# A change to a kernel

A Trainium2 kernel in raw Bass. Each change is traced through the code before it is run; then its result is given, and at the end why.

## The inputs

From the reference program:

~~~python
kernel_name = 'mk_early_fusion_d1_tok_img768_r4_2a2ab4'
~~~

The reference program's inputs, by name, type and shape:

~~~text
x: float32 [32, 3, 96, 96]
txt: float32 [32, 128, 192]
L0_tok_ln1_g: float32 [768]
L0_tok_ln1_b: float32 [768]
L0_tok_W_lin: float32 [768, 192]
L0_tok_b_lin: float32 [192]
L0_tok_ln2_g: float32 [192]
L0_tok_ln2_b: float32 [192]
L0_tok_pos_embedding: float32 [1, 37, 192]
L0_tok_cls_token: float32 [1, 1, 192]
L0_attn_Wq: float32 [192, 192]
L0_attn_bq: float32 [192]
L0_attn_Wk: float32 [192, 192]
L0_attn_bk: float32 [192]
L0_attn_Wv: float32 [192, 192]
L0_attn_bv: float32 [192]
L0_ffn_ln1_g: float32 [192]
L0_ffn_ln1_b: float32 [192]
L0_ffn_in_w: float32 [576, 192]
L0_ffn_in_b: float32 [576]
L0_ffn_out_w: float32 [192, 192]
L0_ffn_out_b: float32 [192]
L0_ffn_mlp_w1: float32 [192, 768]
L0_ffn_mlp_b1: float32 [768]
L0_ffn_mlp_w2: float32 [768, 192]
L0_ffn_mlp_b2: float32 [192]
L0_ffn_ln2_g: float32 [192]
L0_ffn_ln2_b: float32 [192]
L0_ffn_gate_w: float32 [4, 192]
L0_ffn_gate_b: float32 [4]
L0_ffn_exp_w1: float32 [4, 192, 768]
L0_ffn_exp_b1: float32 [4, 768]
L0_ffn_exp_w2: float32 [4, 768, 192]
L0_ffn_exp_b2: float32 [4, 192]
~~~

## The kernel

This version passes the check below. Parts that the changes do not touch are left out, as marked.

~~~python
from contextlib import ExitStack
import numpy as np
import concourse.bass as bass
from concourse import mybir
F32 = mybir.dt.float32
F32R = mybir.dt.float32r
ALU = mybir.AluOpType
ACT = mybir.ActivationFunctionType
AX_X = mybir.AxisListType.X
I32 = mybir.dt.int32
P = 128
B = 32
NPATCH = 36
NIMG = NPATCH + 1
NTXT = 128
S = NIMG + NTXT
SE = S + S % 2
D = 192
DA = D + 1
PD = 768
HID = 768
NH = 12
HD = D // NH
NE = 4
NF = NE + 1
PAIRS = B // 2
KP = PD // P
KH = HID // P
KD = (128, 64)
KA = (128, 65)
EPS = 1e-5
TB = 120
TG = 4
GT = TB * TG
GROUPS = B * S // GT
ROWS = B * S
# ... lines 37 to 44 stand in the diff
LIST_ROWS = NE * REGION + GT
BLOCKS = LIST_ROWS // GT
FILL = 3
assert BLOCKS % FILL == 0 and BLOCKS // FILL == PAIRS - 1
# ... lines 49 to 64 left out
        self.sem, self.eng, self.base, self.k = sem, eng, 0, 0
    def at(self, base):
        self.base, self.k = base, 0
    def link(self, ins):
        self.k += 1
        ins.then_inc(self.sem, 1)
        self.eng.wait_ge(self.sem, self.base + self.k)
# ... lines 72 to 74 left out
def build_program(nc, a, out):
    ctx = ExitStack()
    def sem(name):
# ... lines 78 to 84 stand in the diff
    PS = ctx.enter_context(nc.psum_tensor("PS", [P, 8, 512], F32))
    ident = sb(ctx, "ident", [P, P])
# ... lines 87 to 92 left out
    gwf = sb(ctx, "gwf", [P, 2, NE])
    gbb = sb(ctx, "gbb", [P, NE])
    token_id = sb(ctx, "token_id", [TB, GROUPS, TG], I32)
# ... lines 96 to 107 left out
    VL = sb(one, "VL", [P, 3, D])
    MT = sb(one, "MT", [P, 2, D])
    MI = sb(one, "MI", [P, D])
# ... lines 111 to 120 left out
    own = sb(one, "own", [P, 4])
    qb = sb(one, "qb", [P, 6])
    Q = sb(one, "Q", [P, 6, 2 * D])
    K = sb(one, "K", [P, 2, 2, NIMG + S])
    VX = sb(one, "VX", [P, 2, 2, NH, 32])
# ... lines 126 to 145 left out
        at = 0
# ... lines 147 to 157 left out
    H1 = sb(one, "H1", [P, 3, D])
# ... lines 159 to 164 left out
    two = ctx
# ... lines 166 to 175 left out
    b2r = sb(two, "b2r", [P, NF, D], F32R)
# ... lines 177 to 179 left out
    st2 = sb(two, "st2", [TB, TG, 6])
    mv2 = sb(two, "mv2", [TB, TG, 2])
    ve2 = sb(two, "ve2", [TB, TG])
    rs2 = sb(two, "rs2", [TB, TG])
    lg = sb(two, "lg", [TB, TG, NE])
# ... lines 185 to 191 left out
    gex = sb(two, "gex", [TB, TG, NE])
    den = sb(two, "den", [TB, TG])
    flag = sb(two, "flag", [TB, 4])
    nth = sb(two, "nth", [TB, TOPK])
    region = sb(two, "region", [TB, NE])
    carry = sb(two, "carry", [TB, NE])
    pos = sb(two, "pos", [TB, TG, NE])
    pick = sb(two, "pick", [TB, TG, TOPK, NE])
    dest_f = sb(two, "dest_f", [TB, TG, TOPK])
    dest = sb(two, "dest", [TB, 2, TG, TOPK], I32)
# ... lines 202 to 218 left out
    cs = sb(two, "cs", [TB, TILES, TG])
    ids = sb(two, "ids", [TB, TILES, TG], I32)
    XH = sb(two, "XH", [P, 2, GT], F32R)
    XL = sb(two, "XL", [P, 2, GT], F32R)
# ... lines 223 to 235 stand in the diff
    const_in = sem("const_in")
    ident_ready = sem("ident_ready")
# ... lines 238 to 264 left out
    h1_stored = sem("h1_stored")
# ... lines 266 to 293 left out
    raw_in = [sem(f"raw_in{f}") for f in range(NF)]
# ... lines 295 to 297 left out
    w2hi_ready = sem("w2hi_ready")
    w2lo_ready = sem("w2lo_ready")
# ... lines 300 to 306 stand in the diff
    zfT_ps = sem("zfT_ps")
    zf_ready = sem("zf_ready")
    gate_ps = sem("gate_ps")
    ldiff_ready = sem("ldiff_ready")
    lexp_ready = sem("lexp_ready")
    sel_ready = sem("sel_ready")
# ... lines 313 to 319 stand in the diff
    hid_ready = sem("hid_ready")
    down_ps = sem("down_ps")
    down_read = sem("down_read")
# ... lines 323 to 330 stand in the diff
    w1_in = [sem("w1_in0"), sem("w1_in1")]
# ... lines 332 to 336 left out
    def probT_views(g):
# ... lines 338 to 340 left out
        dst = PT[:, 3 * r + c, :, :]
        if t < 2:
# ... lines 343 to 348 stand in the diff
    NCONST = 4
    NVEC = 14
    def bc(ap, n):
        return ap.rearrange("(o d) -> o d", o=1).to_broadcast([n, ap.shape[-1]])
    @block.sync
    def _(sp):
        sp.wait_ge(zeroed, 1)
        def load_patches(i):
            for b in range(2):
                sp.dma_start(XP[64 * b + 1:64 * b + NIMG, :],
                             a["patches"][bass.ds(2 * i + b, 1)].rearrange("o n d -> (o n) d")).then_inc(patches_in, 16)
        def load_text(i):
            sp.dma_start(H[:, 0:2, :], a["txt"][bass.ds(2 * i, 2)].rearrange("b p d -> p b d")).then_inc(txt_in, 16)
# ... lines 362 to 367 left out
        def store_tile(i, src, dst, done):
            sp.dma_start(dst[bass.ds(2 * i, 2), NIMG:S, :].rearrange("b p d -> p b d"), src[:, 0:2, :]).then_inc(done, 16)
            for b in range(2):
                sp.dma_start(dst[bass.ds(2 * i + b, 1), 0:NIMG, :].rearrange("o n d -> (o n) d"),
                             src[64 * b:64 * b + NIMG, 2, :]).then_inc(done, 16)
        def next_patches(i):
            sp.wait_ge(xn_ready, i)
# ... lines 375 to 381 stand in the diff
            sp.wait_ge(x1_ready, i + 1)
            store_tile(i, X1, x1d, x1_stored)
# ... lines 384 to 390 left out
        def load_raw(f):
            s = raw_in[f]
            w1 = a["mlp_w1"] if f == 0 else a["exp_w1"][f - 1]
            w2 = a["mlp_w2"] if f == 0 else a["exp_w2"][f - 1]
            sp.dma_start(rw1[:, f, 0, :], w1[0:P, :]).then_inc(s, 16)
            for r in range(2):
                sp.dma_start(rw1[64 * r:64 * r + 64, f, 1, :], w1[P:D, :]).then_inc(s, 16)
            sp.dma_start(rw2[:, f, :, :], w2.rearrange("(k p) d -> p k d", p=P)).then_inc(s, 16)
# ... lines 399 to 412 left out
        def fill(n):
            for k in range(FILL):
                to = listd[bass.ds(n * FILL * GT + k * GT, GT), :].rearrange("(a p) c -> p a c", p=TB)
                sp.dma_start(to, empty[:, :, :]).then_inc(filled, 16)
        sp.wait_ge(empty_ready, 3)
        sp.dma_start(out[ROWS:ROWS + GT, :].rearrange("(a p) d -> p a d", p=TB), empty[:, :, 0:D]).then_inc(filled, 16)
# ... lines 419 to 427 left out
        x1_store(PAIRS - 4)
        h1_store(PAIRS - 2, True)
# ... lines 430 to 436 stand in the diff
        sp.wait_ge(x1_stored, (PAIRS - 3) * 48 + 1)
        for n in range(XBUF):
            load_x(n)
        x1_store(PAIRS - 3)
# ... lines 441 to 465 stand in the diff
                         w1d[bass.ds(e, 1)].rearrange("o p h -> (o p) h")).then_inc(w1_in[at], 16)
        def load_tile(i, at):
            start = sp.value_load(plan[0:1, 1, i:i + 1], min_val=0, max_val=LIST_ROWS - GT)
# ... lines 469 to 484 stand in the diff
            sp.wait_ge(actT_ps, GROUPS + i - 1)
            sp.wait_ge(meta_ready, i - 1)
            load_tile(i, i % 2)
            sp.wait_ge(up_ps, (GROUPS + i - 1) * KH)
            load_w1(i, i % 2)
        for w in range(2):
            sp.wait_ge(added[w], 16 * TG * ((TILES + 1 - w) // 2))
        assert nvec[0] == NVEC, nvec
    @block.gpsimd
    def _(pool):
# ... lines 495 to 507 left out
        nc.gpsimd.memset(PX[:, :, :, S:NTXT + 64], 0.0).then_inc(pool_step, 1)
# ... lines 509 to 512 left out
        for half in range(2):
            own = VX[64 * half:64 * half + NIMG, 1, :, :, HD:HD + 1].rearrange("p b (g s r) e -> p (b g) s r e", s=2, r=2)
# ... lines 515 to 519 left out
        nc.gpsimd.iota(empty[:, :, D + NE].bitcast(I32), [[TB, TG]], base=ROWS, channel_multiplier=1).then_inc(empty_ready, 1)
        nc.gpsimd.iota(token_id[:, :, :], [[GT, GROUPS], [TB, TG]], base=0, channel_multiplier=1).then_inc(empty_ready, 1)
# ... lines 522 to 551 left out
        pool.wait_ge(x1_ready, PAIRS)
# ... lines 553 to 562 left out
        nc.gpsimd.memset(ZF[64:P, 1, :], 0.0).then_inc(pool_step, 1)
        pool.wait_ge(pool_step, 10)
        for e in range(NE):
            nc.gpsimd.memset(region[:, e:e + 1], float(e * REGION))
            nc.gpsimd.memset(carry[:, e:e + 1], float(e * REGION))
            nc.gpsimd.memset(expert_no[:, e:e + 1], float(e))
        for k in range(TOPK):
# ... lines 570 to 611 stand in the diff
        def copy(dst, src, scale=1.0):
            return nc.scalar.activation(dst, src, ACT.Copy, scale=scale)
# ... lines 614 to 619 left out
        def transposed(dst, bank, rows, ready):
            copy(dst[:, 0, :, :], PS[:, bank, 0:2 * D].rearrange("p (b c) -> p b c", b=2))
            copy(dst[0:rows, 1, :, :], PS[0:rows, bank + 1, 0:2 * D].rearrange("p (b c) -> p b c", b=2)).then_inc(ready, 1)
        def exps(i, u):
# ... lines 624 to 626 left out
            for c in range(3):
                for r in range(2):
                    to = r * (NTXT + 64)
# ... lines 630 to 643 left out
        def lin_y(j):
            for m in range(2):
                act.wait_ge(lin_y_ps, j * 2 + m + 1)
                copy(YB[0:KA[m], m, :, :], PS[0:KA[m], 6 + m, 0:2 * S].rearrange("p (b q) -> p b q", b=2)).then_inc(lin_y_ready, 1)
        def lin_v(j):
            act.wait_ge(lin_v_ps, j + 1)
            copy(VL[:, 0:2, :], PS[:, 6, 0:2 * D].rearrange("p (b d) -> p b d", b=2))
            copy(VL[:, 2, :], PS[:, 7, 0:D]).then_inc(lin_v_ready, 1)
        def lin_m(j):
# ... lines 653 to 655 left out
            copy(MI[:, 0:S], PS[:, 7, 0:S]).then_inc(lin_m_ready, 1)
# ... lines 657 to 660 left out
        def queries(j):
            for m, vs in ((0, (0, 2)), (0, (1, 3)), (2, (4,)), (2, (5,))):
# ... lines 663 to 665 left out
                for v in vs:
                    to = Q[:, v, :].rearrange("p (b q) -> p b q", b=2)[:, :, 0:S]
# ... lines 668 to 671 left out
        def contextsT(i, b):
# ... lines 673 to 675 left out
            copy(CT[:, 0:2, 2 * P + 64 * b:2 * P + 64 * b + NIMG], src[:, :, P:S]).then_inc(ctxT_ready, 1)
        def w1_high(f):
            if f == 0:
                act.wait_ge(v_ready, PAIRS)
                act.wait_ge(ub_ready, PAIRS)
# ... lines 681 to 739 left out
        act.wait_ge(x1_ready, PAIRS)
# ... lines 741 to 746 left out
        def gate_input(n):
            act.wait_ge(zfT_ps, n + 1)
            for k in range(2):
                last = scaled(k, ZF[0:KD[k], k, :])
            last.then_inc(zf_ready, 1)
        def row_high(i):
            at = xbuf(i)
            act.wait_ge(actT_ps, GROUPS + i + 1)
            act.wait_ge(actT_ready, GROUPS + i)
# ... lines 756 to 759 left out
        def gelu(base, m, bias):
            act.wait_ge(up_ps, base + m + 1)
            act.wait_ge(hid_ready, base + m + 1)
            nc.scalar.activation(GF[:, m % 3, :], PS[:, 2 + m % 2, 0:GT], ACT.Gelu, bias=bias, scale=1.0).then_inc(gelu_ready, 1)
        def mlp_gelus(n, ms):
            for m in ms:
                gelu(n * KH, m, b1c[:, 0, m:m + 1])
                act.wait_ge(gelu_ready, n * KH + m + 1 + 2)
# ... lines 768 to 779 stand in the diff
                    w2_high(f)
        for n in range(GROUPS):
            step(n, n % 2)
        def turn(i):
            base = (GROUPS + i + 1) * KH
            if i + 1 in (0, EARLY):
                act.wait_ge(plan_ready, 1 if i < 0 else 2)
            e = act.value_load(plan[0:1, 0, i + 1:i + 2], min_val=0, max_val=NE - 1)
            for m in range(KH):
                gelu(base, m, b1c[:, bass.ds(e + 1, 1), m:m + 1].rearrange("p a b -> p (a b)"))
                if m == KH // 2 - 1 and i < 0:
                    row_high(i + 2)
                if m == KH // 2 - 1 and i == 0:
                    gate_input(GROUPS - 1)
            if i >= 0 and i + 2 < TILES:
                row_high(i + 2)
# ... lines 796 to 798 left out
    def _(dve):
        steps = Steps(dve_step, dve)
        tt, ts, cp = nc.vector.tensor_tensor, nc.vector.tensor_scalar, nc.vector.tensor_copy
# ... lines 802 to 808 left out
        cp(fb_rep[0:64, 1, :], fb[0:64, 1:2].to_broadcast([64, P])).then_inc(setup_dve, 1)
# ... lines 810 to 813 left out
        tt(vb[:, :], vb[:, :], PS[:, 4, 0:D], ALU.add).then_inc(setup_dve, 1)
# ... lines 815 to 827 left out
        nc.vector.memset(mx[:, 0, 0:1], 0.0).then_inc(h1_stored, 1)
# ... lines 829 to 831 left out
        def stats(j, k, src, n, wide=False):
# ... lines 833 to 838 left out
            ts(ve[:, k - 1, 0:n], mv[:, k - 1, 0:n, 1], EPS, None, ALU.add).then_inc(var_ready[k - 1], 1)
# ... lines 840 to 861 left out
        def lin_out(j):
            dve.wait_ge(lin_ps, j + 1)
            dve.wait_ge(h1_stored, j * 48 + 1)
            tt(H1[:, 0:2, :], PS[:, 6:8, 0:D], H[:, 0:2, :], ALU.add)
            for b in range(2):
                rows = slice(64 * b, 64 * b + 64)
# ... lines 868 to 871 left out
        def u_stats(j, first):
            if not first:
                dve.wait_ge(ub_ready, j)
            normed(j, 4, lambda t: H1[:, t, :], lambda t: U[:, t, :], 3).then_inc(u_ready, 1)
            dve.wait_ge(u_ready, j + 1)
            stats(j, 5, lambda t: U[:, t, :], 3)
        def z_low(j):
            dve.wait_ge(zT_high, j + 1)
            tt(ZL[:, :], PS[:, 6, 0:2 * D], ZH[:, :].bitcast(F32), ALU.subtract)
            tt(ZS[64:P, :], PS[0:64, 7, 0:2 * D], ZS[0:64, :].bitcast(F32), ALU.subtract).then_inc(zT_ready, 1)
# ... lines 882 to 895 left out
        def probsT(i, *gs):
            for g in gs:
                dve.wait_ge(probT_ps, i * 18 + g + 1)
                cp(*probT_views(g)).then_inc(probT_dve_ready, 1)
        def keys(j, m):
            dve.wait_ge(qk_ps, j * 3 + (0, 3, 2)[m])
            def part(src, to, at, key, n):
# ... lines 903 to 917 left out
        def contexts(i):
            for t in range(3):
# ... lines 920 to 922 left out
                tt(CN[:, t, :].rearrange("p (h e) -> p h e", h=NH), src[:, :, 0:HD],
                   rec[:, t, :].unsqueeze(2).to_broadcast([P, NH, HD]), ALU.mult).then_inc(ctx_ready, 1)
        def normedT(i):
            dve.wait_ge(cnT_ps, i + 1)
            cp(CNT[:, 0, :], PS[:, 0, 0:3 * P])
            cp(CNT[:, 1, :], PS[:, 1, 0:3 * P]).then_inc(cnT_ready, 1)
        def x1_out(i):
# ... lines 930 to 933 left out
            tt(X1[:, 2, :], PS[:, 4, 0:D], UB[:, 2, :], ALU.add).then_inc(x1_ready, 1)
        def w1_low(f):
            dve.wait_ge(w1hi_ready, f + 1)
            for k in range(2):
                last = tt(w1_parts(f)[:, 2 * k + 1, :], rw1[:, f, k, :], w1_parts(f)[:, 2 * k, :].bitcast(F32), ALU.subtract)
            last.then_inc(w1lo_ready, 1)
        def w2_low(f):
            dve.wait_ge(w2hi_ready, f + 1)
            tt(w2r[:, f, :, D:2 * D], rw2[:, f, :, :], w2r[:, f, :, 0:D].bitcast(F32), ALU.subtract).then_inc(w2lo_ready, 1)
# ... lines 943 to 1004 left out
        before = steps.base + steps.k
# ... lines 1006 to 1014 left out
        def token_low(n, at):
            dve.wait_ge(actT_hi, n + 1)
            tt(XL[:, at, :], PS[:, 0, 0:GT], XH[:, at, :].bitcast(F32), ALU.subtract)
            tt(XS[64:P, at, :], PS[0:64, 1, 0:GT], XS[0:64, at, :].bitcast(F32), ALU.subtract).then_inc(actT_ready, 1)
        nc.vector.memset(mx[:, 0, 0:1], 0.0).then_inc(hid_ready, 3)
        nc.vector.memset(mx[:, 0, 1:2], 0.0).then_inc(gelu_ready, 2)
        nc.vector.memset(mx[:, 0, 2:3], 0.0).then_inc(down_read, 4)
        cp(pad[:, :], ident[:, 0:1]).then_inc(phase_done, 1)
# ... lines 1023 to 1033 left out
        def row_low(i):
# ... lines 1035 to 1037 left out
            tt(XS[64:P, at, :], ZF[0:64, 1, :], XS[0:64, at, :].bitcast(F32), ALU.subtract).then_inc(actT_ready, 1)
        def mlp_hidden(n, ms):
            for m in ms:
                dve.wait_ge(high_ready, n * KH + m + 1)
                tt(GL[0][:, m, :], GF[:, m % 3, :], GH[0][:, m, :].bitcast(F32), ALU.subtract).then_inc(hid_ready, 1)
        def row_hidden(i, at, ms):
            base = (GROUPS + i) * KH
            for m in ms:
                dve.wait_ge(gelu_ready, base + m + 1 + 2)
                steps.link(cp(GH[at][:, m, :], GF[:, m % 3, :]))
                tt(GL[at][:, m, :], GF[:, m % 3, :], GH[at][:, m, :].bitcast(F32), ALU.subtract).then_inc(hid_ready, 1)
# ... lines 1049 to 1064 stand in the diff
            for t in range(TG):
                last = nc.vector.bn_aggr(mv2[:, t, :], st2[:, t, :])
# ... lines 1067 to 1083 stand in the diff
            lj = lg[:, :, :].unsqueeze(2).to_broadcast([TB, TG, NE, NE])
            le = lg[:, :, :].unsqueeze(3).to_broadcast([TB, TG, NE, NE])
            tt(gtm[:, :, :, :], lj, le, ALU.is_gt)
            steps.link(tt(eqm[:, :, :, :], lj, le, ALU.is_equal))
            steps.link(tt(eqm[:, :, :, :], eqm[:, :, :, :],
                          tri[0:TB, :, :].unsqueeze(1).to_broadcast([TB, TG, NE, NE]), ALU.mult))
            steps.link(tt(gtm[:, :, :, :], gtm[:, :, :, :], eqm[:, :, :, :], ALU.add))
            steps.link(nc.vector.tensor_reduce(rank[:, :, :], gtm[:, :, :, :], AX_X, ALU.add))
            ts(sel[:, :], rank[:, :, :].rearrange("p t e -> p (t e)"), float(TOPK), None, ALU.is_lt).then_inc(sel_ready, 1)
# ... lines 1093 to 1111 stand in the diff
            cp(dest[:, at, :, :], dest_f[:, :, :]).then_inc(dest_ready, 1)
        def row_meta(i, at, q):
            dve.wait_ge(rows_in[at], 16 * q + 16)
            steps.link(tt(cs4[:, :, :], RT[:, at, :, D:D + NE], one_hot[:, i, :].unsqueeze(1).to_broadcast([TB, TG, NE]), ALU.mult))
            nc.vector.tensor_reduce(cs[:, i, :], cs4[:, :, :], AX_X, ALU.add)
            cp(ids[:, i, :], RT[:, at, :, D + NE].bitcast(I32)).then_inc(meta_ready, 1)
# ... lines 1118 to 1124 left out
        def assign(lo, n):
# ... lines 1126 to 1135 left out
            ts(plan[:, 1, lo:lo + n], tile_start[:, 0:n], float(LIST_ROWS - GT), None, ALU.min).then_inc(plan_ready, 1)
        def plan_early():
            tiles_of_lists(ALU.is_ge, 1)
            steps.link(nc.vector.tensor_reduce(full[:, :], ntile_gt[:, :, :], AX_X, ALU.add))
            running_sum(full)
            steps.link(ts(ntile[:, :], ahead[:, :], -1.0, None, ALU.mult))
            steps.link(ts(taken[:, :], ntile[:, :], float(EARLY), 0.0, ALU.add, ALU.max))
            tt(taken[:, :], taken[:, :], full[:, :], ALU.min)
            assign(0, EARLY)
        def plan_late():
            tiles_of_lists(ALU.is_gt, 0)
            steps.link(nc.vector.tensor_reduce(ntile[:, :], ntile_gt[:, :, :], AX_X, ALU.add))
            steps.link(tt(full[:, :], ntile[:, :], taken[:, :], ALU.subtract))
            running_sum(full)
            steps.link(tt(ntile[:, :], taken[:, :], ahead[:, :], ALU.subtract))
            assign(EARLY, TILES - EARLY)
        def step(n):
# ... lines 1153 to 1186 stand in the diff
            at, q = i % 2, i // 2
            dve.wait_ge(meta_ready, i + 1)
            if q > 0:
                dve.wait_ge(added[at], 16 * TG * q)
            for t in ts_of:
                dve.wait_ge(down_ps, (GROUPS + i) * TG + t + 1)
                w = cs[:, i, t:t + 1]
                steps.link(ts(YO[:, at, t, :], PS[0:TB, 4 + t, 0:D], w, None, ALU.mult))
                stt(YO[:, at, t, :], PS[0:TB, 4 + t, D:2 * D], w, YO[:, at, t, :], ALU.mult, ALU.add).then_inc(down_read, 1)
                dve.wait_ge(down_read, (GROUPS + i + 1) * TG + t + 1)
                cp(flag[:, t:t + 1], ident[0:TB, 0:1]).then_inc(y_ready, 1)
        def rows_next(i):
            if i < TILES:
                row_low(i)
                row_meta(i, i % 2, i // 2)
# ... lines 1202 to 1238 stand in the diff
    def _(pe):
        def mm(o, l, r, start=True, stop=True):
            return nc.tensor.matmul(o, l, r, start=start, stop=stop)
        def tr(o, x, rows=P):
            return nc.tensor.transpose(o, x, ident[0:rows, 0:rows])
# ... lines 1244 to 1275 left out
        def scores(i, u, first=False):
# ... lines 1277 to 1286 left out
            for c in range(3):
                for half in range(2):
                    rows = slice(64 * half, 64 * half + 64)
# ... lines 1290 to 1329 left out
        def lin_y(j):
            pe.wait_ge(xaT_ready, j + 1)
            for m in range(2):
                for k in range(2):
                    last = mm(PS[0:KA[m], 6 + m, 0:2 * S].rearrange("p (b q) -> p b q", b=2), AT[0:KA[k], k, P * m:P * m + KA[m]],
                              XAT[0:KA[k], k, :, 0:S], k == 0, k == 1)
                last.then_inc(lin_y_ps, 1)
        def lin_v(j):
            pe.wait_ge(lin_y_ready, j * 2 + 1)
            for b in range(2):
# ... lines 1340 to 1347 stand in the diff
            pe.wait_ge(lin_v_ready, j + 1)
            for b in range(2):
# ... lines 1350 to 1367 stand in the diff
            if patch:
                pe.wait_ge(xnT_ready, j + 2)
            transpose_set(Z, 6, KD, zT_ps)
        def split_product(o, ws, cols, weights_stay, first_of=None):
            zh, zl, zs = (cols(t) for t in (ZH, ZL, ZS))
            parts = ((ws[:, 0], zh), (ws[:, 1], zh), (ws[:, 0], zl), (ws[:, 2], zs), (ws[:, 3], zs))
# ... lines 1374 to 1494 left out
        def transpose_group(x, ps):
            for t in range(TG):
                for k in range(2):
                    last = tr(PS[0:KD[k], k, TB * t:TB * t + TB], x[:, t, P * k:P * k + KD[k]], TB)
            last.then_inc(ps, 1)
        def tokens_in(n):
            pe.wait_ge(x_in[n % XBUF], 16 * (n // XBUF) + 16)
            transpose_group(X[:, n % XBUF, :, :], actT_ps)
# ... lines 1503 to 1513 stand in the diff
                mm(o, w(0, m), xl, False, False)
                mm(o, w(1, m), xh, False, False)
                mm(o, w(2, m), xs, False, False)
                mm(o, w(3, m), xs, False, True).then_inc(up_ps, 1)
# ... lines 1518 to 1573 stand in the diff
        pe.wait_ge(w1lo_ready, 1)
        for n in range(GROUPS):
            step(n, n % 2)
        def turn(i):
            at, last = i % 2, GROUPS - 1
            if i + 1 < TILES:
# ... lines 1580 to 1590 stand in the diff
                    pe.wait_ge(plan_ready, 2)
                if i == 0:
                    pe.wait_ge(plan_ready, 1)
                    pe.wait_ge(w2lo_ready, NF)
# ... lines 1595 to 1612 stand in the diff
_RENAMED = {
    "txt": "txt", "lnp_g": "L0_tok_ln1_g", "lnp_b": "L0_tok_ln1_b", "W_lin": "L0_tok_W_lin", "b_lin": "L0_tok_b_lin",
    "ln2_g": "L0_tok_ln2_g", "ln2_b": "L0_tok_ln2_b", "pos": "L0_tok_pos_embedding", "cls": "L0_tok_cls_token",
# ... lines 1616 to 1622 left out
def attention_constants(np_, v):
# ... lines 1624 to 1634 left out
    for k in range(2):
        rows, n = slice(128 * k, 128 * k + KD[k]), KD[k]
# ... lines 1637 to 1639 left out
        for at in range(0, 128, n):
            to = slice(at, at + n)
# ... lines 1642 to 1674 left out
~~~

## The check

Each version is built for the chip and then run in the instruction-level simulator with its race detector on. The run must end, and the outputs must be finite and agree with the reference within bounds. A version can fail by a data race, a semaphore race, a deadlock, NaN or inf, wrong values, a read of memory that it has not written, or a refusal by the build. The simulator fills memory that was never written with NaN and refuses most reads of bytes that still belong to an earlier tile. The race detector takes semaphore waits and drains, with what follows from them, as order. Queue order serves between TensorE's matmuls and transposes, except in the row-tile case below; on another engine it does not order a compute instruction's write after an earlier compute instruction's read, whatever the distance. It also counts as data races, when nothing orders them, two engines on one PSUM bank and 32-partition quadrant, reads included; two matmuls from different row tiles of one tiling mode into one bank and quadrant; and two Pool instructions in which different Q7 cores both read or both write the same 16 partitions, the cores being counted from each operand's start partition. A wait on an engine's compute instruction covers its earlier compute instructions. Most reads of SBUF or PSUM bytes last written under another tensor's name are refused, padding included.

## Change 1, to the kernel above

~~~diff
--- before.py
+++ after.py
@@ -37,8 +37,9 @@
 assert GROUPS * GT == ROWS
 TOPK = 2
 RC = D + NE + 1
-XBUF = 3
-EARLY_GROUPS = GROUPS - 4
+XBUF = 4
+RBUF = 3
+EARLY_GROUPS = GROUPS - 5
 EARLY = -(-(EARLY_GROUPS * GT * TOPK - NE * (GT - 1)) // GT)
 TILES = (ROWS * TOPK) // GT + NE - 1
 REGION = ROWS
@@ -78,7 +79,7 @@
         return ctx.enter_context(nc.semaphore(name))
     def sb(stack, name, shape, dt=F32):
         return stack.enter_context(nc.sbuf_tensor(name, shape, dt))
-    h1d = nc.dram_tensor("h1_scratch", [B, S, D], F32, kind="Internal").ap()
+    h1_out = out[0:ROWS, :].rearrange("(b s) d -> b s d", s=S)
     x1d = nc.dram_tensor("x1_scratch", [B, S, D], F32, kind="Internal").ap()
     listd = nc.dram_tensor("expert_rows", [LIST_ROWS, RC], F32, kind="Internal").ap()
     w1d = nc.dram_tensor("expert_w1_parts", [NE, P, 4 * HID], F32, kind="Internal").ap()
@@ -223,13 +224,15 @@
     XS = sb(two, "XS", [P, 2, GT], F32R)
     ZF = sb(two, "ZF", [P, 2, GT])
     earlier_f = ZF[0:TB, 0, 0:TB]
-    HH = sb(two, "HH", [TB, TG, D])
-    X2 = sb(two, "X2", [TB, TG, D])
+    R0 = sb(two, "R0", [TB, TG, RC])
+    sb(two, "spare_two", [P, 2 * TG * D - TG * RC - 480])
     X = sb(two, "X", [TB, XBUF, TG, D])
     GF = sb(two, "GF", [P, 3, GT])
     GH0 = sb(two, "GH0", [P, KH, GT], F32R)
     GL0 = sb(two, "GL0", [P, KH, GT], F32R)
-    R = sb(two, "R", [TB, 2, TG, RC])
+    R1 = sb(two, "R1", [TB, TG, RC])
+    R2 = sb(two, "R2", [TB, TG, RC])
+    R = (R0, R1, R2)
     GH1 = sb(two, "GH1", [P, KH, GT], F32R)
     GL1 = sb(two, "GL1", [P, KH, GT], F32R)
     GH, GL = (GH0, GH1), (GL0, GL1)
@@ -300,7 +303,6 @@
     empty_ready = sem("empty_ready")
     filled = sem("filled")
     x_in = [sem(f"x_in{b}") for b in range(XBUF)]
-    hh_in = sem("hh_in")
     actT_ps = sem("actT_ps")
     actT_hi = sem("actT_hi")
     actT_ready = sem("actT_ready")
@@ -313,7 +315,7 @@
     prefix_ps = sem("prefix_ps")
     prefix_read_done = sem("prefix_read_done")
     dest_ready = sem("dest_ready")
-    scattered = [sem("scattered0"), sem("scattered1")]
+    scattered = [sem(f"scattered{b}") for b in range(RBUF)]
     up_ps = sem("up_ps")
     gelu_ready = sem("gelu_ready")
     high_ready = sem("high_ready")
@@ -323,8 +325,7 @@
     var2_ready = sem("var2_ready")
     rstd2_ready = sem("rstd2_ready")
     z2_ready = sem("z2_ready")
-    acc_init = sem("acc_init")
-    base_stored = sem("base_stored")
+    base_stored = [sem(f"base_stored{b}") for b in range(XBUF)]
     plan_ready = sem("plan_ready")
     rows_in = [sem("rows_in0"), sem("rows_in1")]
     w1_stored = sem("w1_stored")
@@ -343,6 +344,10 @@
             return dst[:, :, D * t:D * t + P], src.rearrange("p (h q) -> p h q", h=3)
         return dst.rearrange("p h (b q) -> p h b q", b=2)[:, :, :, P:D], src.rearrange("p (h b q) -> p h b q", h=3, b=2)
     HALF = (range(KH // 2), range(KH // 2, KH))
+    GATE_AT = 2 * D
+    PREFIX_AT = GATE_AT + TG * NE
+    def prefix_bank(n):
+        return 4 if n < GROUPS - 2 else 7
     def xbuf(i):
         return (i + 1) % 2
     block = ctx.enter_context(nc.Block())
@@ -375,7 +380,7 @@
             load_patches(i)
         def h1_store(i, more):
             sp.wait_ge(h1_ready, i + 1)
-            store_tile(i, H1, h1d, h1_stored)
+            store_tile(i, H1, h1_out, h1_stored)
             if more:
                 load_text(i + 1)
         def x1_store(i):
@@ -430,7 +435,7 @@
         fill(PAIRS - 3)
         def rows(t, n):
             return t[bass.ds(n * GT, GT), :].rearrange("(a p) d -> p a d", p=TB)
-        x1_rows, h1_rows = (t.rearrange("b s d -> (b s) d") for t in (x1d, h1d))
+        x1_rows = x1d.rearrange("b s d -> (b s) d")
         def load_x(n):
             sp.dma_start(X[:, n % XBUF, :, :], rows(x1_rows, n)).then_inc(x_in[n % XBUF], 16)
         assert XBUF * GT <= (PAIRS - 3) * 2 * S
@@ -441,25 +446,14 @@
         h1_store(PAIRS - 1, False)
         x1_store(PAIRS - 2)
         x1_store(PAIRS - 1)
-        sp.wait_ge(h1_stored, PAIRS * 48 + 1)
         sp.wait_ge(x1_stored, PAIRS * 48 + 1)
-        def load_hh(n):
-            sp.dma_start(HH[:, :, :], rows(h1_rows, n)).then_inc(hh_in, 16)
-        def step(n):
-            if n + XBUF < GROUPS:
-                sp.wait_ge(var2_ready, n + 1)
-                load_x(n + XBUF)
-            sp.wait_ge(acc_init, n + 1)
-            sp.dma_start(rows(out, n), HH[:, :, :]).then_inc(base_stored, 16)
-            sp.wait_ge(base_stored, 16 * n + 16)
-            if n + 1 < GROUPS:
-                load_hh(n + 1)
-        load_hh(0)
         for f in range(1, NF):
             sp.wait_ge(w1lo_ready, f + 1)
             sp.dma_start(w1d[f - 1], w1_parts(f).rearrange("p a h -> p (a h)").bitcast(F32)).then_inc(w1_stored, 16)
-        for n in range(GROUPS - 2):
-            step(n)
+        for n in range(XBUF, GROUPS):
+            sp.wait_ge(z2_ready, n - XBUF + 1)
+            sp.wait_ge(base_stored[n % XBUF], 16 * (n // XBUF))
+            load_x(n)
         def load_w1(i, at):
             e = sp.value_load(plan[0:1, 0, i:i + 1], min_val=0, max_val=NE - 1)
             sp.dma_start(w1r[:, 1 + at, :, :].rearrange("p a h -> p (a h)").bitcast(F32),
@@ -469,16 +463,14 @@
             sp.dma_start(RT[:, at, :, :], listd[bass.ds(start, GT), :].rearrange("(a p) c -> p a c", p=TB)).then_inc(rows_in[at], 16)
         def lists_ready(groups, plans):
             sp.wait_ge(plan_ready, plans)
-            for w in range(2):
-                sp.wait_ge(scattered[w], 16 * TG * TOPK * ((groups + 1 - w) // 2))
+            for w in range(RBUF):
+                sp.wait_ge(scattered[w], 16 * TG * TOPK * ((groups + RBUF - 1 - w) // RBUF))
         sp.wait_ge(w1_stored, 16 * NE)
         sp.wait_ge(filled, FILLED)
         lists_ready(EARLY_GROUPS, 1)
         for i in range(2):
             load_tile(i, i)
             load_w1(i, i)
-        for n in range(GROUPS - 2, GROUPS):
-            step(n)
         for i in range(2, TILES):
             if i == EARLY:
                 lists_ready(GROUPS, 2)
@@ -570,42 +562,60 @@
             last = nc.gpsimd.memset(nth[:, k:k + 1], float(k))
         nc.gpsimd.iota(plan[:, 0, :], [[1, TILES]], base=0, channel_multiplier=0)
         nc.gpsimd.iota(plan[:, 1, :], [[GT, TILES]], base=0, channel_multiplier=0).then_inc(pool_step, 1)
-        def acc(n):
-            pool.wait_ge(hh_in, n * 16 + 16)
-            nc.gpsimd.tensor_tensor(HH[:, :, :], X2[:, :, :], HH[:, :, :], ALU.add).then_inc(acc_init, 1)
+        def rows_to_out(n):
+            nc.gpsimd.dma_start(out[n * GT:n * GT + GT, :].rearrange("(a p) d -> p a d", p=TB), X[:, n % XBUF, :, :],
+                                accum_op=ALU.add).then_inc(base_stored[n % XBUF], 16)
         def lexp(n):
             pool.wait_ge(ldiff_ready, n + 1)
             nc.gpsimd.tensor_tensor(lex[:, :, :], euler[:, :, :], ldf[:, :, :], ALU.pow).then_inc(lexp_ready, 1)
-        def scatter(n, at):
-            pool.wait_ge(dest_ready, n + 1)
-            for t in range(TG):
-                for k in range(TOPK):
-                    nc.gpsimd.indirect_dma_start(
-                        listd[:, :], bass.IndirectOffsetOnAxis(ap=dest[:, at, t, k:k + 1], axis=0), R[:, at, t, :], None,
-                        bounds_check=NE * REGION - 1, oob_is_err=False).then_inc(scattered[at], 16)
-        def routed(n):
+        def scatter(n, parts=range(TG * TOPK)):
+            for part in parts:
+                t, k = part // TOPK, part % TOPK
+                if part == 0:
+                    pool.wait_ge(dest_ready, n + 1)
+                nc.gpsimd.indirect_dma_start(
+                    listd[:, :], bass.IndirectOffsetOnAxis(ap=dest[:, n % 2, t, k:k + 1], axis=0), R[n % RBUF][:, t, :], None,
+                    bounds_check=NE * REGION - 1, oob_is_err=False).then_inc(scattered[n % RBUF], 16)
+        def rstd2(n):
             pool.wait_ge(var2_ready, n + 1)
             nc.gpsimd.tensor_tensor(rs2[:, :], ve2[:, :], eps_half[0:TB, 0:TG], ALU.pow).then_inc(rstd2_ready, 1)
-            acc(n)
+        def step(n):
             if n > 0:
-                scatter(n - 1, (n - 1) % 2)
-            lexp(n)
+                rstd2(n - 1)
+                rows_to_out(n - 1)
+            if n > 2:
+                scatter(n - 3, range(4, 6))
+            if n > 1:
+                lexp(n - 2)
+            if n > 2:
+                scatter(n - 3, range(6, 8))
+            if n > 1:
+                scatter(n - 2, range(0, 4))
         pool.wait_ge(filled, FILLED)
+        pool.wait_ge(h1_stored, PAIRS * 48 + 1)
         for n in range(GROUPS):
-            routed(n)
+            step(n)
+        rstd2(GROUPS - 1)
+        rows_to_out(GROUPS - 1)
+        scatter(GROUPS - 3, range(4, 8))
+        lexp(GROUPS - 2)
         def add_tile(i):
             for t in range(TG):
                 pool.wait_ge(y_ready, i * TG + t + 1)
                 if i == 0 and t == 0:
-                    pool.wait_ge(base_stored, 16 * GROUPS)
+                    for b in range(XBUF):
+                        pool.wait_ge(base_stored[b], 16 * ((GROUPS + XBUF - 1 - b) // XBUF))
                 if i > 0 and t == 0:
                     pool.wait_ge(added[(i - 1) % 2], 16 * TG * ((i - 1) // 2 + 1))
                 nc.gpsimd.indirect_dma_start(
                     out[:, :], bass.IndirectOffsetOnAxis(ap=ids[:, i, t:t + 1], axis=0), YO[:, i % 2, t, :], None,
                     bounds_check=ROWS + GT - 1, oob_is_err=True, compute_op=ALU.add).then_inc(added[i % 2], 16)
         add_tile(0)
-        scatter(GROUPS - 1, (GROUPS - 1) % 2)
-        for i in range(1, TILES):
+        scatter(GROUPS - 2)
+        lexp(GROUPS - 1)
+        add_tile(1)
+        scatter(GROUPS - 1)
+        for i in range(2, TILES):
             add_tile(i)
     @block.scalar
     def _(act):
@@ -768,12 +778,12 @@
                 copy(GH[0][:, m, :], GF[:, m % 3, :]).then_inc(high_ready, 1)
         def step(n, at):
             mlp_gelus(n, range(KH))
-            if n > 0:
-                gate_input(n - 1)
             if n + 1 < GROUPS:
                 token_high(n + 1, 1 - at)
             else:
                 row_high(0)
+            if n > 0:
+                gate_input(n - 1)
             if n == 0:
                 w1_high(NF - 1)
                 for f in range(1, NF):
@@ -1049,16 +1059,16 @@
         def mlp_sum(n):
             for t in range(TG):
                 dve.wait_ge(down_ps, n * TG + t + 1)
-            if n > 0:
-                dve.wait_ge(acc_init, n)
-            else:
+            if n == 0:
                 dve.wait_ge(x1_stored, PAIRS * 48 + 1)
-            steps.link(tt(X2[:, :, :], PS[0:TB, 4:8, 0:D], X[:, n % XBUF, :, :], ALU.add))
-            steps.link(tt(X2[:, :, :], PS[0:TB, 4:8, D:2 * D], X2[:, :, :], ALU.add))
-            cp(flag[:, 0:1], X2[:, 0, 0:1]).then_inc(down_read, 4)
-        def mlp_stats(ts):
+                dve.wait_ge(h1_stored, PAIRS * 48 + 1)
+            x = X[:, n % XBUF, :, :]
+            steps.link(tt(x, PS[0:TB, 4:8, 0:D], x, ALU.add))
+            steps.link(tt(x, PS[0:TB, 4:8, D:2 * D], x, ALU.add))
+            cp(flag[:, 0:1], X[:, n % XBUF, 0, 0:1]).then_inc(down_read, 4)
+        def mlp_stats(n, ts):
             for t in ts:
-                last = nc.vector.bn_stats(st2[:, t, :], X2[:, t, :])
+                last = nc.vector.bn_stats(st2[:, t, :], X[:, n % XBUF, t, :])
             steps.link(last)
         def mlp_moments():
             nc.vector.memset(pad[:, 0:1], 0.0)
@@ -1067,17 +1077,17 @@
             steps.link(last)
             ts(ve2[:, :], mv2[:, :, 1], EPS, None, ALU.add).then_inc(var2_ready, 1)
         def x2_normed(n):
-            at, q = n % 2, n // 2
+            to, q = R[n % RBUF], n // RBUF
             dve.wait_ge(rstd2_ready, n + 1)
             if q > 0:
-                dve.wait_ge(scattered[at], 16 * TG * TOPK * q)
+                dve.wait_ge(scattered[n % RBUF], 16 * TG * TOPK * q)
             for t in range(TG):
-                last = ts(R[:, at, t, 0:D], X2[:, t, :], mv2[:, t, 0:1], rs2[:, t:t + 1], ALU.subtract, ALU.mult)
+                last = ts(to[:, t, 0:D], X[:, n % XBUF, t, :], mv2[:, t, 0:1], rs2[:, t:t + 1], ALU.subtract, ALU.mult)
             last.then_inc(z2_ready, 1)
-            cp(R[:, at, :, D + NE].bitcast(I32), token_id[:, n, :])
+            cp(to[:, :, D + NE].bitcast(I32), token_id[:, n, :])
         def routing(n):
             dve.wait_ge(gate_ps, n + 1)
-            steps.link(tt(lg[:, :, :], PS[0:TB, 2, GT:GT + TG * NE].rearrange("p (t e) -> p t e", t=TG),
+            steps.link(tt(lg[:, :, :], PS[0:TB, 7, GATE_AT:GATE_AT + TG * NE].rearrange("p (t e) -> p t e", t=TG),
                           gbb[0:TB, :].unsqueeze(1).to_broadcast([TB, TG, NE]), ALU.add))
             steps.link(nc.vector.tensor_reduce(top[:, :], lg[:, :, :], AX_X, ALU.max))
             tt(ldf[:, :, :], lg[:, :, :], top[:, :].unsqueeze(2).to_broadcast([TB, TG, NE]), ALU.subtract).then_inc(ldiff_ready, 1)
@@ -1093,19 +1103,21 @@
             tt(pick[:, :, :, :], rank[:, :, :].unsqueeze(2).to_broadcast([TB, TG, TOPK, NE]),
                nth[:, :].unsqueeze(1).unsqueeze(3).to_broadcast([TB, TG, TOPK, NE]), ALU.is_equal)
         def weights(n):
-            at = n % 2
             dve.wait_ge(lexp_ready, n + 1)
             steps.link(stt(gex[:, :, :], rank[:, :, :], float(TOPK), lex[:, :, :], ALU.is_lt, ALU.mult))
             steps.link(nc.vector.tensor_reduce(den[:, :], gex[:, :, :], AX_X, ALU.add))
             steps.link(nc.vector.reciprocal(den[:, :], den[:, :]))
-            tt(R[:, at, :, D:D + NE], gex[:, :, :], den[:, :].unsqueeze(2).to_broadcast([TB, TG, NE]), ALU.mult)
+            tt(R[n % RBUF][:, :, D:D + NE], gex[:, :, :], den[:, :].unsqueeze(2).to_broadcast([TB, TG, NE]), ALU.mult)
         def prefix_read(n):
             dve.wait_ge(prefix_ps, n + 1)
-            steps.link(tt(pos[:, :, :], PS[0:TB, 3, GT:GT + TG * NE].rearrange("p (t e) -> p t e", t=TG),
+            o = PS[0:TB, prefix_bank(n), PREFIX_AT:PREFIX_AT + TG * NE + NE]
+            steps.link(tt(pos[:, :, :], o[:, 0:TG * NE].rearrange("p (t e) -> p t e", t=TG),
                           carry[:, :].unsqueeze(1).to_broadcast([TB, TG, NE]), ALU.add))
-            tt(carry[:, :], carry[:, :], PS[0:TB, 3, GT + TG * NE:GT + TG * NE + NE], ALU.add).then_inc(prefix_read_done, 1)
+            tt(carry[:, :], carry[:, :], o[:, TG * NE:TG * NE + NE], ALU.add).then_inc(prefix_read_done, 1)
         def positions(n):
             at = n % 2
+            if n > 1:
+                dve.wait_ge(scattered[(n - 2) % RBUF], 16 * TG * TOPK * ((n - 2) // RBUF + 1))
             steps.link(tt(pick[:, :, :, :], pick[:, :, :, :],
                           pos[:, :, :].unsqueeze(2).to_broadcast([TB, TG, TOPK, NE]), ALU.mult))
             steps.link(nc.vector.tensor_reduce(dest_f[:, :, :], pick[:, :, :, :], AX_X, ALU.add))
@@ -1153,34 +1165,33 @@
             later = n > 0
             if later:
                 mlp_sum(n - 1)
-                mlp_stats((0, 1))
+                mlp_stats(n - 1, (0, 1))
             mlp_hidden(n, (0,))
             if later:
-                mlp_stats((2, 3))
+                mlp_stats(n - 1, (2, 3))
             mlp_hidden(n, (1,))
             if later:
                 mlp_moments()
-            mlp_hidden(n, range(2, KH))
+            mlp_hidden(n, (2, 3))
             if later:
                 x2_normed(n - 1)
-            else:
-                w1_low(NF - 1)
-            if n > 1:
-                weights(n - 2)
-                positions(n - 2)
-            if n - 2 == EARLY_GROUPS - 1:
-                plan_early()
-            if 1 <= n < NF:
-                w2_low(n)
-            if later:
-                routing(n - 1)
+            mlp_hidden(n, (4, 5))
             if n + 1 < GROUPS:
                 token_low(n + 1, (n + 1) % 2)
             else:
                 row_low(0)
                 row_meta(0, 0, 0)
-            if later:
-                prefix_read(n - 1)
+            if n == 0:
+                w1_low(NF - 1)
+            if 1 <= n < NF:
+                w2_low(n)
+            if n - 3 == EARLY_GROUPS - 1:
+                plan_early()
+            if n > 1:
+                routing(n - 2)
+                weights(n - 2)
+                prefix_read(n - 2)
+                positions(n - 2)
         for n in range(GROUPS):
             step(n)
         def row_out(i, ts_of):
@@ -1202,37 +1213,33 @@
         def turn_before_first():
             n = GROUPS - 1
             mlp_sum(n)
-            mlp_stats((0, 1))
+            mlp_stats(n, (0, 1))
             row_hidden(0, 0, (0,))
-            mlp_stats((2, 3))
+            mlp_stats(n, (2, 3))
             row_hidden(0, 0, (1,))
             mlp_moments()
             row_hidden(0, 0, (2, 3))
             rows_next(1)
             row_hidden(0, 0, (4, 5))
             x2_normed(n)
-            weights(n - 1)
-            positions(n - 1)
-        def first_turn():
-            n = GROUPS - 1
-            row_hidden(1, 1, range(KH))
-            routing(n)
-            row_out(0, (0, 1))
-            rows_next(2)
-            prefix_read(n)
-            row_out(0, (2, 3))
-            weights(n)
-            positions(n)
+            routing(n - 1)
         def turn(i):
+            n = GROUPS - 2 + i
             if i + 1 < TILES:
                 row_hidden(i + 1, (i + 1) % 2, range(KH))
             row_out(i, (0, 1))
             rows_next(i + 2)
             row_out(i, (2, 3))
-            if i == 1:
+            if i < 2:
+                weights(n)
+                prefix_read(n)
+                positions(n)
+            if i == 0:
+                routing(n + 1)
+            if i == 2:
                 plan_late()
         turn_before_first()
-        first_turn()
+        turn(0)
         for i in range(1, TILES):
             turn(i)
     @block.tensor
@@ -1340,8 +1347,8 @@
                 for k in range(2):
                     mm(PS[:, 6, b * D:(b + 1) * D], XAT[0:KA[k], k, b, 0:P], wva[0:KA[k], k, :], k == 0, k == 1)
             pe.wait_ge(lin_y_ready, j * 2 + 2)
-            for b in range(2):
-                for k in range(2):
+            for k in range(2):
+                for b in range(2):
                     last = mm(PS[64 * b:64 * b + 64, 7, 0:D], XAT[0:KA[k], k, b, P:D], wva[0:KA[k], k, :], k == 0, k == 1)
             last.then_inc(lin_v_ps, 1)
         def lin_m(j):
@@ -1350,18 +1357,24 @@
                 for k in range(2):
                     last = mm(PS[:, 6, b * S:(b + 1) * S], XAT[0:KA[k], k, b, 0:P], YB[0:KA[k], k, b, :], k == 0, k == 1)
             last.then_inc(lin_m_ps, 1)
-            for b in range(2):
-                for k in range(2):
+            for k in range(2):
+                for b in range(2):
                     last = mm(PS[64 * b:64 * b + 64, 7, 0:S], XAT[0:KA[k], k, b, P:D], YB[0:KA[k], k, b, :], k == 0, k == 1)
             last.then_inc(lin_m_ps, 1)
         def lin_tokens(j, b):
             if b == 0:
                 pe.wait_ge(lin_m_ready, j + 1)
-            image = slice(64 * b, 64 * b + NIMG)
-            for o, q in ((PS[:, 6 + b, 0:D], slice(0, P)), (PS[64 * b:64 * b + 64, 6 + b, D:2 * D], slice(P, D))):
-                mm(o, MT[:, b, q], VL[:, b, :], True, False)
-                last = mm(o, MI[image, q], VL[image, 2, :], False, True)
+            o, q = PS[:, 6 + b, 0:D], slice(0, P)
+            mm(o, MT[:, b, q], VL[:, b, :], True, False)
+            mm(o, MI[64 * b:64 * b + NIMG, q], VL[64 * b:64 * b + NIMG, 2, :], False, True)
             if b == 1:
+                q = slice(P, D)
+                image_out = [PS[64 * c:64 * c + 64, 6 + c, D:2 * D] for c in range(2)]
+                for c in range(2):
+                    mm(image_out[c], MT[:, c, q], VL[:, c, :], True, False)
+                for c in range(2):
+                    own = slice(64 * c, 64 * c + NIMG)
+                    last = mm(image_out[c], MI[own, q], VL[own, 2, :], False, True)
                 last.then_inc(lin_ps, 1)
         def z_T(j, patch):
             pe.wait_ge(z_ready, j + 1)
@@ -1503,11 +1516,9 @@
         def rows_T(i):
             pe.wait_ge(rows_in[i % 2], 16 * (i // 2) + 16)
             transpose_group(RT[:, i % 2, :, :], actT_ps)
-        def up(s, at, w, ms, routed=0):
+        def up(s, at, w, ms):
             xh, xl, xs = XH[:, at, :], XL[:, at, :], XS[:, at, :]
             for m in ms:
-                if routed and m < 2:
-                    pe.wait_ge((ldiff_ready, prefix_read_done)[m], routed)
                 o = PS[:, 2 + m % 2, 0:GT]
                 pe.wait_ge(gelu_ready, s * KH + m + 1)
                 mm(o, w(0, m), xh, True, False)
@@ -1518,56 +1529,63 @@
         def down(s, gh, gl, w, bias, ts):
             for t in ts:
                 bank = PS[0:TB, 4 + t, :]
-                if t == 0:
-                    pe.wait_ge(hid_ready, s * KH + KH + 3)
                 pe.wait_ge(down_read, s * TG + t + 1)
                 for k in range(KH):
+                    if t == 0:
+                        pe.wait_ge(hid_ready, s * KH + k + 1 + 3)
                     mm(bank[:, 0:2 * D], gh[:, k, TB * t:TB * t + TB], w(k, 2 * D), k == 0, False)
                     mm(bank[:, 0:D], gl[:, k, TB * t:TB * t + TB], w(k, D), False, False)
                 mm(bank[:, 0:D], ones[:, :], bias, False, True).then_inc(down_ps, 1)
         def gate(n, s):
             pe.wait_ge(zf_ready, n + 1)
-            pe.wait_ge(gelu_ready, s * KH + KH - 1 + 2)
+            pe.wait_ge(down_read, s * TG + 3 + 1)
+            if n > 0:
+                pe.wait_ge(ldiff_ready, n)
             for t in range(TG):
+                o = PS[0:TB, 7, GATE_AT + NE * t:GATE_AT + NE * t + NE]
                 for k in range(2):
-                    last = mm(PS[0:TB, 2, GT + NE * t:GT + NE * t + NE], ZF[:, k, TB * t:TB * t + TB], gwf[:, k, :], k == 0, k == 1)
+                    last = mm(o, ZF[:, k, TB * t:TB * t + TB], gwf[:, k, :], k == 0, k == 1)
             last.then_inc(gate_ps, 1)
         def prefix(n, s):
             pe.wait_ge(sel_ready, n + 1)
-            pe.wait_ge(gelu_ready, s * KH + KH + 2)
-            o, w = PS[0:TB, 3, GT:GT + TG * NE], TG * NE
+            pe.wait_ge(down_read, s * TG + 3 + 1)
+            if n > 0:
+                pe.wait_ge(prefix_read_done, n)
+            o, w = PS[0:TB, prefix_bank(n), PREFIX_AT:PREFIX_AT + TG * NE], TG * NE
             mm(o, earlier[:, :], sel[:, :], True, False)
             for d in range(1, TG):
                 mm(o[:, NE * d:w], ones[0:TB, :], sel[:, 0:w - NE * d], False, d == TG - 1)
-            o = PS[0:TB, 3, GT + w:GT + w + NE]
+            o = PS[0:TB, prefix_bank(n), PREFIX_AT + w:PREFIX_AT + w + NE]
             for t in range(TG):
                 last = mm(o, ones[0:TB, :], sel[:, NE * t:NE * t + NE], t == 0, t == TG - 1)
             last.then_inc(prefix_ps, 1)
         mlp_w1 = lambda part, m: w1r[:, 0, part, P * m:P * m + P]
         mlp_w2 = lambda k, n: w2r[:, 0, k, 0:n]
-        def gated_T(n, at):
+        def gated_T(n):
             pe.wait_ge(z2_ready, n + 1)
-            transpose_group(R[:, at, :, :], zfT_ps)
+            pe.wait_ge(actT_ready, n + 3)
+            transpose_group(R[n % RBUF], zfT_ps)
         def step(n, at):
             later = n > 0
             pe.wait_ge(actT_ready, n + 1)
-            up(n, at, mlp_w1, range(KH), max(n - 1, 0))
+            up(n, at, mlp_w1, range(KH))
             if n == 0:
                 pe.wait_ge(w2lo_ready, 1)
                 pe.wait_ge(pool_step, 11)
-            down(n, GH[0], GL[0], mlp_w2, b2r[:, 0, :], (0,))
-            if later:
-                gated_T(n - 1, 1 - at)
-            down(n, GH[0], GL[0], mlp_w2, b2r[:, 0, :], (1,))
-            if later:
-                gate(n - 1, n)
             if n + 1 < GROUPS:
                 tokens_in(n + 1)
             else:
                 rows_T(0)
+            if n > 2:
+                pe.wait_ge(prefix_read_done, n - 2)
+            down(n, GH[0], GL[0], mlp_w2, b2r[:, 0, :], (0, 1))
+            if later:
+                gated_T(n - 1)
             down(n, GH[0], GL[0], mlp_w2, b2r[:, 0, :], (2,))
             if later:
-                prefix(n - 1, n)
+                gate(n - 1, n)
+            if n > 1:
+                prefix(n - 2, n)
             down(n, GH[0], GL[0], mlp_w2, b2r[:, 0, :], (3,))
         tokens_in(0)
         pe.wait_ge(phase_done, 3)
@@ -1580,11 +1598,11 @@
                 w1 = lambda part, m: w1r[:, 2 - at, part, P * m:P * m + P]
                 pe.wait_ge(w1_in[1 - at], 16 * ((i + 1) // 2) + 16)
                 pe.wait_ge(actT_ready, GROUPS + i + 2)
-                up(GROUPS + i + 1, xbuf(i + 1), w1, HALF[0], (GROUPS - 1, 0, GROUPS)[i + 1] if i < 2 else 0)
+                up(GROUPS + i + 1, xbuf(i + 1), w1, HALF[0])
                 if i < 0:
                     rows_T(1)
                 if i == 0:
-                    gated_T(last, last % 2)
+                    gated_T(last)
                 up(GROUPS + i + 1, xbuf(i + 1), w1, HALF[1])
             if i >= 0:
                 if i == EARLY:
@@ -1595,18 +1613,21 @@
                 e = pe.value_load(plan[0:1, 0, i:i + 1], min_val=0, max_val=NE - 1)
                 w2 = lambda k, n: w2r[:, bass.ds(e + 1, 1), k, 0:n].rearrange("p o c -> p (o c)")
                 b2 = b2r[:, bass.ds(e + 1, 1), :].rearrange("p o c -> p (o c)")
-                if i > 0:
-                    if i + 2 < TILES:
-                        rows_T(i + 2)
-                    down(GROUPS + i, GH[at], GL[at], w2, b2, range(TG))
-                else:
-                    down(GROUPS, GH[0], GL[0], w2, b2, (0,))
-                    gate(last, GROUPS + 1)
-                    down(GROUPS, GH[0], GL[0], w2, b2, (1,))
+                if 0 < i < TILES - 2:
+                    rows_T(i + 2)
+                if i == 0:
+                    pe.wait_ge(prefix_read_done, GROUPS - 2)
+                down(GROUPS + i, GH[at], GL[at], w2, b2, (0, 1, 2))
+                if i == 0:
+                    gate(last, GROUPS)
                     rows_T(2)
-                    down(GROUPS, GH[0], GL[0], w2, b2, (2,))
-                    prefix(last, GROUPS + 1)
-                    down(GROUPS, GH[0], GL[0], w2, b2, (3,))
+                if i < 2:
+                    prefix(last - 1 + i, GROUPS + i)
+                if i == 1:
+                    pe.wait_ge(ldiff_ready, GROUPS)
+                if i == 2:
+                    pe.wait_ge(prefix_read_done, GROUPS)
+                down(GROUPS + i, GH[at], GL[at], w2, b2, (3,))
         for i in range(-1, TILES):
             turn(i)
     ctx.close()
~~~

### Trace

1. The diff, in order.
   - Constants: XBUF 3 to 4, new RBUF = 3, EARLY_GROUPS = GROUPS - 5.
   - `h1d` becomes `h1_out`, a view of `out`.
   - SBUF: HH and X2 go, R0 and `spare_two` come, X grows, R becomes (R0, R1, R2).
   - Semaphores: `hh_in` and `acc_init` go; `scattered` becomes three, `base_stored` four.
   - PSUM: gate moves to bank 7 columns 384..399, prefix to columns 400..419 of bank 4, or of bank 7 for the last two groups.
   - SP: `load_hh` and `step` go; `load_x(n)` waits on `z2_ready` and `base_stored`.
   - Pool: an accumulating DMA `rows_to_out`, split scatters, a new tail.
   - ACT: `gate_input` moves after `token_high`/`row_high`.
   - DVE: sums in X in place; routing one step later.
   - PE: k/b loops swapped, image matmuls regrouped, `down` waits per k, gate/prefix/gated_T moved.

2. Constants. GROUPS = 32*165/480 = 11, and TILES = 22 + 3 = 25. EARLY = ceil((6*960 - 4*479)/480) = ceil(8.008) = 9. `plan_early` runs at n - 3 == 5, so n = 8, after `prefix_read(5)` in step 7 and before `prefix_read(6)`: carry holds exactly groups 0..5. `lists_ready(6, 1)` asks two groups per semaphore; `lists_ready(11, 2)` asks 4, 4, 3. The counts agree.

3. SBUF. R0 takes 4*197 = 788 words, the spare 1536 - 788 - 480 = 268, X 3072. X runs over about 1060..4130 where it ran over 1536..3840, and later tensors move up about 300 words (about 1,200 bytes). Could the early `load_x` of slots 0..3 hit a live attention buffer? The layout lines are left out, so this stays open. R0 is written only in `x2_normed(0)`, after `mlp_sum(0)` waits for both `x1_stored` and `h1_stored`; that replaces SP's removed `h1_stored` wait. `load_tile` needs `plan_ready`, which is later still.

4. X reuse. `load_x(4)` waits for `z2_ready` 1 and `base_stored[0]` 16. The first covers the DVE's `bn_stats`, sums and normalisation of group 0, the second the DMA read. PE's `tokens_in(0)` precedes the `down_ps` that `mlp_sum(0)` waited for. `load_x(10)` waits for `z2_ready` 7 and `base_stored[2]` 32, which is groups 2 and 6. In `mlp_sum`, each instruction has one PSUM input and is linked to the next.

5. `out`. Does the accumulate meet other writes? Pool waits `h1_stored, PAIRS * 48 + 1` before any `rows_to_out`, and `rstd2(n - 1)` waits for `var2_ready`, which covers the sum. `add_tile(0)` waits for base counts 3, 3, 3, 2 times 16, which totals 11 groups. The Trainium skill, on DMA, says accumulate is only for the GpSimd queue and must wait for an earlier DMA's semaphore; both hold.

6. R and dest. `x2_normed(3)` waits for `scattered[0]` 128, issued whole by Pool step 3 (`scatter(0, 4..8)`); DVE needs it in step 4. `positions(n)` waits for scatter n-2: for n = 10, `scattered[2]` 384 means groups 2, 5 and 8, all issued before `add_tile(0)`. Group 6 cannot raise `scattered[0]` before group 3 is complete, so no wait is met by foreign increments. Every word of a scattered row is written before `dest_ready`: 192 values, 4 weights, 1 id.

7. Bank 7 in the loop. `gate(n-1)` in PE step n waits for `down_read` 4n + 4 (`mlp_sum(n-1)` done) and `ldiff_ready` n-1. Then `down` t=3 writes the same bank. Can the DVE read the gate during that? `routing(n-1)` is in DVE step n+1, behind `mlp_sum(n)`, which waits for all four `down_ps`. PE's next write to bank 7 is `gate(n)`, behind `ldiff_ready` n. No overlap remains, and the gate's start flag falls when no group is open in the bank.

8. Bank 4. `prefix(n-2)` follows `down` t=0 of step n, whose sums are closed; clearing bits leaves data. `prefix_read(n-2)` waits for `prefix_ps`, while PE writes only bank 7 or the up banks. The next write to bank 4 is `down` t=0 in step n+1, after `prefix_read_done` n-1. For n = 10, `prefix(8)` is in bank 4 and turn 0 waits for `prefix_read_done` 9.

9. The tail in bank 7. Turn 0: `gate(10, 11)` waits for `down_read` 48, which is 4 + 44, and `ldiff_ready` 10 from `routing(9)`. `prefix(9)` follows, then `down` t=3. DVE turn 0 passes `row_out(0, (2, 3))` before `prefix_read(9)` and `routing(10)`, so it reads after t=3. Turn 1: `prefix(10)` waits for `sel_ready` 11, then `down` t=3, and DVE reads after `row_out(1, (2, 3))`. Turn 2 waits for `prefix_read_done` 11 before t=3. Each read is fenced on both sides.

10. Banks 0/1 and ZF. `row_low` reads ZF, and `gate_input(9)` now follows `row_high(0)` on ACT. Is ZF overwritten before `row_low(0)` reads it? `gate_input(9)` waits for `zfT_ps` 10, and `gated_T(9)` waits for `actT_ready` 12: eleven tokens plus `row_low(0)`. For `gated_T(10)` it is 13, `row_low(1)`. In the other direction `row_high(1)` needs `rows_T(1)`, issued after `gate(9)`; PE matmuls complete in order. `tokens_in(n+1)` comes after `gate(n-2)`, which waited for `zf_ready`.

11. Deadlock, a middle step n. DVE `x2_normed(n-1)` needs Pool `rstd2(n-1)`; Pool's step n-1 ends on `dest_ready` n-2, set by DVE step n-1. DVE `token_low(n+1)` needs PE `tokens_in(n+1)`, right after `up`. `weights(n-2)` needs `lexp(n-2)`, after old scatters only. `prefix(n-2)` needs `gate(n-1)`, hence `gate_input(n-1)`, hence `token_low(n+1)`, which DVE ran before. No cycle.

12. Deadlock, the tail. `lexp(9)` precedes `add_tile(0)` on Pool and needs only `routing(9)` in `turn_before_first`. `add_tile(0)` needs `row_out(0)`; its `rows_next(2)` needs `rows_T(2)`, after `gate(10)`, which needs ACT's `gate_input(10)` at m = 2 and PE's `gated_T(10)` between the halves. `scatter(9)`, `lexp(10)`, `add_tile(1)`, `scatter(10)` follow DVE turns 0 and 1 in order. SP's i = 9 waits for `plan_ready` 2, set in turn 2, long before tile 9.

13. DVE temporaries. `weights(9)` and `positions(9)` precede `routing(10)`, so rank, pick and lex are not lost; `sel` is rewritten after `prefix_read(9)`. `lexp(10)` waits for `ldiff_ready` 11, after `weights(9)` read lex. The links between these cover the same-engine hazards.

14. PE regrouping. In `lin_v` and `lin_m` the interleaved groups sit in quadrants 0-1 and 2-3, and the Trainium skill on PSUM clears per bank and quadrant. In `lin_tokens` the open image groups are in banks 6 and 7. The 37-row operands start at 0 for bank 6 and at 64 for bank 7, so the two row tiles of these operands never share a bank.

15. `down` per-k waits: s*6 + k + 1 + 3 matches three seeds and one increment per m. ACT's GH write is covered through `high_ready`. GH[0] is rewritten only after a later `up_ps`.

16. Weighing: no printed line yields a fault. The riskiest new access is the bank 7 sharing of gate, prefix and `down` t=3; it is closed by `pe.wait_ge(ldiff_ready, n)`, the `prefix_read_done` waits and DVE's `down_ps` waits. What remains open is the unseen overlay under the shifted X and GF, where a race or another tensor's bytes could appear. The forecast is a pass.

Verdict before the run: it passes the check (chance of passing: 77 in 100).

### Result

The version passed the check. It also gave the right result on a Trainium2 chip.

## Why change 1 passed

A near version failed with a semaphore race:

~~~text
SemaphoreRace: Pool (I-1201) increments semaphore 206:base_stored from 16 to 32 and is not ordered after SP (I-265)'s wait for it >= 16, which can be met by Pool (I-1198) (incremented it to 16) and also by this update: on hardware the wait may pass after either.
~~~

From that version to this one:

~~~diff
--- before.py
+++ after.py
@@ -326,5 +326,5 @@
     rstd2_ready = sem("rstd2_ready")
     z2_ready = sem("z2_ready")
-    base_stored = sem("base_stored")
+    base_stored = [sem(f"base_stored{b}") for b in range(XBUF)]
     plan_ready = sem("plan_ready")
     rows_in = [sem("rows_in0"), sem("rows_in1")]
@@ -453,5 +453,5 @@
         for n in range(XBUF, GROUPS):
             sp.wait_ge(z2_ready, n - XBUF + 1)
-            sp.wait_ge(base_stored, 16 * (n - XBUF + 1))
+            sp.wait_ge(base_stored[n % XBUF], 16 * (n // XBUF))
             load_x(n)
         def load_w1(i, at):
@@ -565,5 +565,5 @@
         def rows_to_out(n):
             nc.gpsimd.dma_start(out[n * GT:n * GT + GT, :].rearrange("(a p) d -> p a d", p=TB), X[:, n % XBUF, :, :],
-                                accum_op=ALU.add).then_inc(base_stored, 16)
+                                accum_op=ALU.add).then_inc(base_stored[n % XBUF], 16)
         def lexp(n):
             pool.wait_ge(ldiff_ready, n + 1)
@@ -604,5 +604,6 @@
                 pool.wait_ge(y_ready, i * TG + t + 1)
                 if i == 0 and t == 0:
-                    pool.wait_ge(base_stored, 16 * GROUPS)
+                    for b in range(XBUF):
+                        pool.wait_ge(base_stored[b], 16 * ((GROUPS + XBUF - 1 - b) // XBUF))
                 if i > 0 and t == 0:
                     pool.wait_ge(added[(i - 1) % 2], 16 * TG * ((i - 1) // 2 + 1))
@@ -1116,4 +1117,6 @@
         def positions(n):
             at = n % 2
+            if n > 1:
+                dve.wait_ge(scattered[(n - 2) % RBUF], 16 * TG * TOPK * ((n - 2) // RBUF + 1))
             steps.link(tt(pick[:, :, :, :], pick[:, :, :, :],
                           pos[:, :, :].unsqueeze(2).to_broadcast([TB, TG, TOPK, NE]), ALU.mult))
~~~

The easiest place to break is the reuse of the X slots. `rows_to_out` reads slot `n % XBUF` by DMA, and SP must refill that slot with `load_x` only after that read.

The near version counted all groups on one `base_stored`, and SP waited for 16, meaning group 0. Nothing holds Pool's next `rows_to_out` until SP's wait has passed, or until group 0's DMA has completed. The message names two Pool increments that can meet SP's wait: I-1198 (to 16) and I-1201 (16 to 32), likely groups 0 and 1.

The Trainium skill's DMA page gives the rule: up to 16 engines finish independently, so two DMAs in flight on one semaphore can meet a wait before the first has landed. It asks for one semaphore per in-flight slot.

Here `.then_inc(base_stored[n % XBUF], 16)` and `sp.wait_ge(base_stored[n % XBUF], 16 * (n // XBUF))` do that. The next increment of `base_stored[0]` is group 4's. Pool issues it after `rstd2(4)`, whose `var2_ready` 5 needs `mlp_sum(4)`, hence PE's `tokens_in(4)`, hence `x_in[0]` at 32. Only `load_x(4)`, issued after SP's wait, brings that. `add_tile(0)` waits for the totals 48, 48, 48 and 32.

The trace in hindsight. Steps 4 and 5 decided it, with the right counts per slot. Neither asked whether another group's increment could meet SP's `base_stored` wait; step 6 asked that only for `scattered`, and step 16 ranked bank 7 first.

Step 3 is false in "R0 is written only in x2_normed(0)": `x2_normed` of groups 3, 6 and 9 and `weights` write it too. Step 4 is false in "each instruction has one PSUM input": the two `tt` have one, the `cp` none. Step 8 is false in "PE writes only bank 7 or the up banks": `tokens_in` also writes banks 0 and 1 before the `prefix_read_done` wait. Step 11 is false in "after old scatters only": on Pool `rstd2(n - 1)` and `rows_to_out(n - 1)` come before `lexp(n - 2)` too; they need only `var2_ready`, which DVE sets earlier in the step, so no cycle follows.

Step 3's layout doubt rested on left-out lines; the clean run settles it for this build.

To carry over. When DMAs on several buffer slots report completion, check whether a later slot's DMA can be in flight while a wait for an earlier one is pending and the earlier DMA has not completed. If so, give each slot its own semaphore and trace that its next increment depends on that wait having passed, or on the increments that the wait counted.
